# A change to a kernel

A Trainium2 kernel in raw Bass. Each change is traced through the code before it is run; then its result is given, and at the end why.

## The inputs

From the reference program:

~~~python
kernel_name = 'mk_dlrm_tower_d1_rec_r8_6da897'
~~~

The reference program's inputs, by name, type and shape:

~~~text
dense_ctx: float32 [2048, 16]
ids: int32 [2048, 39]
tbl_0: float32 [125000, 16]
tbl_1: float32 [125000, 16]
tbl_2: float32 [1250, 16]
tbl_3: float32 [125000, 16]
tbl_4: float32 [1000, 16]
tbl_5: float32 [1250, 16]
tbl_6: float32 [12500, 16]
tbl_7: float32 [1000, 16]
tbl_8: float32 [1000, 16]
tbl_9: float32 [125000, 16]
tbl_10: float32 [1250, 16]
tbl_11: float32 [1250, 16]
tbl_12: float32 [12500, 16]
tbl_13: float32 [1000, 16]
tbl_14: float32 [12500, 16]
tbl_15: float32 [1000, 16]
tbl_16: float32 [125000, 16]
tbl_17: float32 [125000, 16]
tbl_18: float32 [12500, 16]
tbl_19: float32 [12500, 16]
tbl_20: float32 [125000, 16]
tbl_21: float32 [1000, 16]
tbl_22: float32 [12500, 16]
tbl_23: float32 [12500, 16]
tbl_24: float32 [125000, 16]
tbl_25: float32 [12500, 16]
tbl_26: float32 [12500, 16]
tbl_27: float32 [12500, 16]
tbl_28: float32 [1250, 16]
tbl_29: float32 [12500, 16]
tbl_30: float32 [1000, 16]
tbl_31: float32 [1250, 16]
tbl_32: float32 [12500, 16]
tbl_33: float32 [1250, 16]
tbl_34: float32 [1000, 16]
tbl_35: float32 [12500, 16]
tbl_36: float32 [1000, 16]
tbl_37: float32 [1000, 16]
tbl_38: float32 [125000, 16]
W_top1: float32 [272, 512]
b_top1: float32 [512]
W_top2: float32 [512, 256]
b_top2: float32 [256]
W_top3: float32 [256, 1]
L0_rec_w0: float32 [39, 39, 128]
L0_rec_w1: float32 [39, 64, 128]
L0_rec_w2: float32 [39, 64, 128]
L0_rec_b0: float32 [128]
L0_rec_b1: float32 [128]
L0_rec_b2: float32 [128]
~~~

## The kernel

This version passes the check below.

~~~python
from contextlib import ExitStack
import concourse.bass as bass
from concourse import mybir
P = 128
B = 2048
F = 39
D = 16
S = 128
HALF = S // 2
BT = B // P
LANES = 4
Q = D // LANES
CHUNK = LANES * P
CHUNKS = BT * Q
ROT = 3
ROWS0 = ROT * F
ROTATIONS = list(range((F + 1) // 2))
T0 = -(-len(ROTATIONS) // ROT)
ROWS = F + ROT * T0
T1 = (F + 1) // 2
I0 = (T0 + 1) // 2
TILES0 = [tuple(range(2 * j, min(2 * j + 2, T0))) for j in range(I0)]
I1 = T1 // 2
PRODS = 8
HIS = 6
LOS = 4
SPREAD_PLACE = 5
TRANSPOSE_PLACE = 13
STACK_PLACE = 19
STORE_PAIR = 4
GATHER_PLACE = 2
SUM_PLACE = 8
EARLY = 25
LAG = 5
H1 = 512
H2 = 256
DENSE = 16
M1 = H1 // P
M2 = H2 // P
NB = 512
VOCAB = [125000, 125000, 1250, 125000, 1000, 1250, 12500, 1000, 1000, 125000, 1250, 1250, 12500, 1000, 12500,
         1000, 125000, 125000, 12500, 12500, 125000, 1000, 12500, 12500, 125000, 12500, 12500, 12500, 1250,
         12500, 1000, 1250, 12500, 1250, 1000, 12500, 1000, 1000, 125000]
ALU = mybir.AluOpType
ACT = mybir.ActivationFunctionType
F32 = mybir.dt.float32
I32 = mybir.dt.int32
F32R = mybir.dt.float32r
WHOLE, V, G = "whole", "V", "G"
KINDS1 = [WHOLE, G, WHOLE, V, V, G, WHOLE, G, V, G]
KINDS2 = [G, V, G, WHOLE, V, WHOLE, G, V, G, G]
HEAD2 = 7
LAYER1 = [(1, j, kind) for j, kind in enumerate(KINDS1)]
LAYER0 = [(0, j, WHOLE) for j in range(I0)]
LAYER2 = [(2, j, kind) for j, kind in enumerate(KINDS2)]
HEAD, TAIL = LAYER2[:HEAD2], LAYER2[HEAD2:]
MID = "T0T0T00"
MIDDLE = [(TAIL if x == "T" else LAYER0)[MID[:i].count(x)] for i, x in enumerate(MID)]
ITEMS = LAYER1 + MIDDLE + HEAD
FIRST_ITEMS = LAYER1 + LAYER0 + HEAD
LAST_ITEMS = LAYER1 + TAIL + HEAD + TAIL
TWICE = len(TAIL)
def count(items, kinds):
    return sum(kind in kinds for _, _, kind in items)
NI = len(ITEMS)
NS = count(ITEMS, (V, G))
WHOLE1, WHOLE2 = ([j for _, j, kind in layer if kind == WHOLE] for layer in (LAYER1, LAYER2))
SPLIT1, SPLIT2 = ([j for _, j, kind in layer if kind != WHOLE] for layer in (LAYER1, LAYER2))
ALL = (WHOLE, V, G)
assert Q % 2 == 0 and NI % PRODS == 0 and NS * Q % HIS == 0 and NS * Q % LOS == 0 and len(TAIL) == 3
def wait_past(eng, sem, value):
    if not isinstance(value, int) or value > 0:
        eng.wait_ge(sem, value)
def before(c, kinds=ALL):
    start = count(LAYER0, kinds)
    if isinstance(c, int) and c == 0:
        return start
    return start + count(FIRST_ITEMS, kinds) + count(ITEMS, kinds) * (c - 1)
def items_of(c):
    if isinstance(c, int):
        return LAYER0 if c < 0 else FIRST_ITEMS if c == 0 else LAST_ITEMS if c == CHUNKS - 1 else ITEMS
    return ITEMS
def upto(c, k, kinds=ALL):
    own = count(items_of(c)[:k + 1], kinds)
    return own if isinstance(c, int) and c < 0 else before(c, kinds) + own
def at(c, layer, j, late=False):
    where = [k for k, item in enumerate(items_of(c)) if item[:2] == (layer, j)]
    return where[-1 if late else 0]
def place(items, k):
    return k - len(TAIL) if items is FIRST_ITEMS else k
def back(c, k, n, kinds=ALL):
    while True:
        for i in range(k - 1, -1, -1):
            n -= items_of(c)[i][2] in kinds
            if n == 0:
                return c, i
        if isinstance(c, int) and c < 0:
            return None
        c, k = c - 1, len(items_of(c - 1))
def dlrm_tower(nc, tables, ids, dense_t, ident, w0a, w0b, w1_whole, w2_whole, w_split, cin_bias, wt1, bt1,
               wt2, bt2, wt3, x0rows, logits, out):
    with ExitStack() as ctx:
        def sb(name, shape, dt=F32):
            return ctx.enter_context(nc.sbuf_tensor(name, shape, dt))
        def ps(name, shape, dt=F32):
            return ctx.enter_context(nc.psum_tensor(name, shape, dt))
        def sem(name):
            return ctx.enter_context(nc.semaphore(name))
        ident_sb = sb("ident_sb", [P, P])
        w0_sb = sb("w0_sb", [P, T0, S])
        w1_sb = sb("w1_sb", [P, 2 * len(WHOLE1), S])
        w2_sb = sb("w2_sb", [P, 2 * len(WHOLE2), S])
        w_hi = sb("w_hi", [P, NS, 2, S], F32R)
        w_lo = sb("w_lo", [P, NS, 2, S], F32R)
        cb_sb = sb("cb_sb", [P, 3])
        wt3_sb = sb("wt3_sb", [P, M2])
        bt1_sb = sb("bt1_sb", [P, M1])
        bt2_sb = sb("bt2_sb", [P, M2])
        ids_sb = sb("ids_sb", [P, F], I32)
        emb = sb("emb", [P, F, D])
        emb_rot = sb("emb_rot", [P, D, ROWS0])
        x0stack = sb("x0stack", [ROWS0, CHUNK])
        x0rot = sb("x0rot", [P, T0, CHUNK])
        x0rep = sb("x0rep", [P, TWICE + I1, 2, CHUNK])
        prod = sb("prod", [P, PRODS, 2, CHUNK])
        hi = sb("hi", [P, HIS, 2, CHUNK], F32R)
        lo = sb("lo", [P, LOS, 2, CHUNK], F32R)
        direct = sb("direct", [P, 2, 2, CHUNK])
        lanesum = sb("lanesum", [P, 2, CHUNK // 2])
        logit = sb("logit", [P, 2, P])
        ps_h = ps("ps_h", [P, 2, CHUNK])
        maps1 = ps("maps1", [P, CHUNK])
        maps2 = ps("maps2", [P, CHUNK])
        ps_z0 = ps("ps_z0", [P, CHUNK])
        ps_z1 = ps("ps_z1", [P, CHUNK])
        ps_z2 = ps("ps_z2", [P, CHUNK])
        ps_x = ps("ps_x", [P, CHUNK])
        stage0 = prod[:, 0:2, :, :].rearrange("p a b n -> p (a b n)")[:, 0:2 * T0 * S] \
            .rearrange("p (a g m) -> p a g m", a=2, m=S)
        stage = x0rep[:, 0:5, :, :].rearrange("p a b n -> p (a b n)")[:, 0:NS * 2 * S] \
            .rearrange("p (k g m) -> p k g m", g=2, m=S)
        once = x0rep[:, I1 - TWICE:I1, :, :].rearrange("p a b n -> p (a b n)")
        dense_sb = once[0:DENSE, 0:B]
        wt1_sb = once[:, B:B + 2 * H1].rearrange("p (k m) -> p k m", k=2)
        wt2_sb = x0rot[:, 0:2, :].rearrange("p a n -> p (a n)").rearrange("p (k m) -> p k m", k=M1)
        wt1d_sb = x0rot[0:DENSE, 2, 0:H1]
        all_logits = x0rep[:, 3:I1 - TWICE, :, :].rearrange("p a b n -> p (a b n)") \
            .rearrange("p (k n) -> p k n", k=2)
        hidden = x0rep[:, 0:3, :, :].rearrange("p a b n -> p (a b) n")
        y_sb = direct[0:1, :, :, :].rearrange("p a b n -> p (a b n)")
        ps_h1 = (ps_h[:, 0, :], ps_h[:, 1, :], maps1[:, :], maps2[:, :])
        s_ids = sem("s_ids")
        s_cin_w = sem("s_cin_w")
        s_mlp_c = sem("s_mlp_c")
        s_mlp_w = sem("s_mlp_w")
        s_spill = sem("s_spill")
        s_reload = sem("s_reload")
        s_store = sem("s_store")
        s_rot = sem("s_rot")
        s_rep = [sem(f"s_rep{j}") for j in range(I1)]
        s_gather = sem("s_gather")
        s_w0 = sem("s_w0")
        s_whi = sem("s_whi")
        s_wlo = sem("s_wlo")
        s_spread = sem("s_spread")
        s_xt = sem("s_xt")
        s_stack = sem("s_stack")
        s_prod = sem("s_prod")
        s_hi = sem("s_hi")
        s_lov = sem("s_lov")
        s_log = sem("s_log")
        s_used = sem("s_used")
        s_maps1 = sem("s_maps1")
        s_maps2 = sem("s_maps2")
        s_direct0 = sem("s_direct0")
        s_direct1 = sem("s_direct1")
        s_direct2 = sem("s_direct2")
        s_add = sem("s_add")
        s_sum = sem("s_sum")
        s_h1 = sem("s_h1")
        s_h1r = sem("s_h1r")
        s_h2 = sem("s_h2")
        s_h2r = sem("s_h2r")
        s_y = sem("s_y")
        s_yc = sem("s_yc")
        s_out = sem("s_out")
        CIN_LOADS = 7
        ADDS = 2 * Q
        block = ctx.enter_context(nc.Block())
        def pair(parity, j):
            return x0rep[:, j + (TWICE if parity and j >= HEAD2 else 0), :, :]
        def wait_lo(eng, c, k):
            kind = items_of(c)[k][2]
            eng.wait_ge(s_lov if kind == V else s_log, upto(c, k, (kind,)))
        def wait_split_free(eng, c, k, buffers):
            past = back(c, k, buffers, (V, G))
            if past:
                eng.wait_ge(s_used, upto(*past))
        def prod_slot(c, k):
            if isinstance(c, int) and c < 0:
                return k
            return (before(0 if isinstance(c, int) and c == 0 else 1) + k) % PRODS
        def split_slot(q, c, k, buffers):
            own = count(items_of(c)[:k], (V, G))
            return (before(c if isinstance(c, int) and c == 0 else Q + q, (V, G)) + own) % buffers
        def make_lo(eng, op, c, q, k, done):
            eng.wait_ge(s_hi, upto(c, k, (V, G)))
            wait_split_free(eng, c, k, LOS)
            op(lo[:, split_slot(q, c, k, LOS), :, :], prod[:, prod_slot(c, k), :, :],
               hi[:, split_slot(q, c, k, HIS), :, :].bitcast(F32),
               ALU.subtract).then_inc(done, 1)
        @block.sync
        def _(sp):
            def store_rows(n, parity):
                sp.wait_ge(s_stack, n + 1)
                sp.nop(nofuse=True)
                if not isinstance(n, int) or n > 1:
                    sp.wait_ge(s_prod, upto(n - 2, I1 - 1))
                    sp.nop(nofuse=True)
                for at_row, rows in ((0, F), (F, ROWS - F)):
                    sp.dma_start(x0rows[parity, at_row:at_row + rows, :], x0stack[0:rows, :]).then_inc(s_store, 16)
            def rotations(n, parity):
                sp.wait_ge(s_store, 32 * (n + 1))
                sp.nop(nofuse=True)
                if not isinstance(n, int) or n > 0:
                    c = n - 2
                    sp.wait_ge(s_prod, upto(c, at(c, 0, I0 - 1)))
                    sp.nop(nofuse=True)
                for i in range(ROT):
                    rows = x0rows[parity, i:i + 1, :]
                    tiles = bass.AP(rows.tensor, rows.offset, [[CHUNK, F], [ROT * CHUNK, T0], [1, CHUNK]])
                    sp.dma_start(x0rot[F * i:F * (i + 1), :, :], tiles).then_inc(s_rot, 16)
            def replicate(n, parity, then=False):
                c = n - 1
                for j in list(range(HEAD2, I1)) + list(range(HEAD2)):
                    if then and j == STORE_PAIR:
                        store_rows(n + 1, 1 - parity)
                    if (not isinstance(n, int) or n > 0) and (2, j) in [x[:2] for x in items_of(c)]:
                        sp.wait_ge(s_prod, upto(c, at(c, 2, j)))
                        sp.nop(nofuse=True)
                    for i in range(2):
                        rows = x0rows[parity, 4 * j + i:4 * j + i + 3:2, :]
                        sp.dma_start(pair(parity, j)[HALF * i:HALF * (i + 1), :, :],
                                     rows[None, :, :].broadcast_to([HALF, 2, CHUNK])).then_inc(s_rep[j], 16)
                if then:
                    rotations(n + 1, 1 - parity)
            def spill(t):
                sp.wait_ge(s_add, ADDS * (t + 1))
                sp.nop(nofuse=True)
                sp.dma_start(logits[:, :, bass.ds(P * t, P)], logit[:, :, :]).then_inc(s_spill, 16)
            def load_ids(t):
                sp.wait_ge(s_gather, 16 * F * t)
                sp.nop(nofuse=True)
                sp.dma_start(ids_sb[:, :], ids[bass.ds(t, 1), :, :].rearrange("o p f -> (o p) f")) \
                    .then_inc(s_ids, 16)
            def step(t, q):
                c = Q * t + q
                replicate(c + 1, (q + 1) % 2, items_of(c + 1) is not LAST_ITEMS)
            sp.dma_start(ids_sb[:, :], ids[0]).then_inc(s_ids, 16)
            for dst, src in ((stage, w_split.rearrange("p (k g) m -> p k g m", g=2)),
                             (stage0[:, 0, :, :], w0a), (stage0[:, 1, :, :], w0b),
                             (ident_sb[:, :], ident), (w1_sb[:, :, :], w1_whole),
                             (w2_sb[:, :, :], w2_whole), (cb_sb[:, :], cin_bias)):
                sp.dma_start(dst, src).then_inc(s_cin_w, 16)
            for dst, src in ((wt3_sb[:, :], wt3), (bt1_sb[:, :], bt1), (bt2_sb[:, :], bt2)):
                sp.dma_start(dst, src).then_inc(s_mlp_c, 16)
            load_ids(1)
            sp.wait_ge(s_wlo, 1)
            store_rows(0, 0)
            rotations(0, 0)
            replicate(0, 0, then=True)
            step(0, 0)
            step(0, 1)
            with sp.Fori(0, BT - 2) as t:
                load_ids(t + 2)
                for q in range(2, Q):
                    step(t, q)
                step(t + 1, 0)
                spill(t)
                step(t + 1, 1)
            for q in range(2, Q):
                step(BT - 2, q)
            step(BT - 1, 0)
            spill(BT - 2)
            for q in range(1, Q - 1):
                step(BT - 1, q)
            end = CHUNKS - 1
            sp.wait_ge(s_prod, upto(end, at(end, 2, I1 - 1)))
            sp.dma_start(dense_sb, dense_t).then_inc(s_mlp_w, 16)
            sp.dma_start(wt1_sb, wt1[0:2 * P, :].rearrange("(k p) m -> p k m", p=P)).then_inc(s_mlp_w, 16)
            sp.dma_start(wt1d_sb, wt1[2 * P:, :]).then_inc(s_mlp_w, 16)
            sp.dma_start(wt2_sb, wt2.rearrange("(k p) m -> p k m", p=P)).then_inc(s_mlp_w, 16)
            sp.wait_ge(s_spill, 16 * (BT - 1))
            sp.wait_ge(s_prod, upto(end, at(end, 2, HEAD2 - 1)))
            sp.dma_start(all_logits[:, :, 0:P * (BT - 1)], logits[:, :, 0:P * (BT - 1)]).then_inc(s_reload, 16)
            sp.wait_ge(s_yc, B // NB)
            sp.dma_start(out.rearrange("b o -> o b"), y_sb).then_inc(s_out, 16)
            sp.wait_ge(s_out, 16)
        @block.gpsimd
        def _(pool):
            def gather(t, fields):
                for f in fields:
                    pool.indirect_dma_start(
                        emb[:, f, :], None, tables[f][:, :],
                        bass.IndirectOffsetOnAxis(ap=ids_sb[:, f:f + 1], axis=0)).then_inc(s_gather, 16)
            def lane_sums(t, q):
                c, half = Q * t + q, CHUNK // 2
                r = direct[:, q % 2, :, :]
                pool.wait_ge(s_direct0, c + 1)
                pool.wait_ge(s_direct1, c + 1)
                pool.wait_ge(s_direct2, c + 1)
                done = ADDS * t + (2 * q - 1 if q else 0)
                wait_past(pool, s_add, done)
                if q == 0:
                    pool.tensor_tensor(lanesum[:, :, :], r[:, :, 0:half], r[:, :, half:], ALU.add) \
                        .then_inc(s_add, 1)
                    pool.wait_ge(s_add, done + 1)
                else:
                    pool.tensor_tensor(lanesum[:, :, :], lanesum[:, :, :], r[:, :, 0:half], ALU.add) \
                        .then_inc(s_add, 1)
                    pool.wait_ge(s_add, done + 1)
                    pool.tensor_tensor(lanesum[:, :, :], lanesum[:, :, :], r[:, :, half:], ALU.add) \
                        .then_inc(s_add, 1)
                    pool.wait_ge(s_add, done + 2)
                pool.sem_inc(s_sum, 1)
                if q == Q - 1:
                    last = isinstance(t, int) and t == BT - 1
                    if last:
                        pool.wait_ge(s_prod, upto(c, at(c, 2, HEAD2 - 1)))
                    else:
                        wait_past(pool, s_spill, 16 * t)
                    pool.tensor_tensor(all_logits[:, :, P * t:] if last else logit[:, :, :],
                                       lanesum[:, :, 0:P], lanesum[:, :, P:half], ALU.add).then_inc(s_add, 1)
            def step(t, q, tile=None, fields=()):
                c = Q * t + q
                items = items_of(c)
                mine = [k for k, (_, _, kind) in enumerate(items) if kind == G]
                start, summed = GATHER_PLACE if q == 2 else 0, SUM_PLACE
                fields = list(fields)
                for n, k in enumerate(mine):
                    if n == summed and (not isinstance(c, int) or c > 0):
                        lane_sums(*((t, q - 1) if q else (t - 1, Q - 1)))
                    if n == start and fields and not (isinstance(c, int) and c < 2):
                        pool.wait_ge(s_ids, 16 * (tile + 1))
                        pool.nop(nofuse=True)
                        pool.wait_ge(s_spread, ROT * tile)
                        pool.nop(nofuse=True)
                    make_lo(pool, pool.tensor_tensor, c, q, k, s_log)
                    if n >= start and fields:
                        take = -(-len(fields) // (len(mine) - n))
                        gather(tile, fields[:take])
                        fields = fields[take:]
                assert not fields
            quarters = [range(F * i // 4, F * (i + 1) // 4) for i in range(4)]
            pool.wait_ge(s_ids, 16)
            gather(0, range(F))
            pool.wait_ge(s_ids, 32)
            pool.wait_ge(s_spread, ROT)
            gather(1, range(EARLY))
            step(0, 0, 1, range(EARLY, (EARLY + F) // 2))
            step(0, 1, 1, range((EARLY + F) // 2, F))
            with pool.Fori(0, BT - 2) as t:
                step(t, 2, t + 2, quarters[0])
                step(t, 3, t + 2, quarters[1])
                step(t + 1, 0, t + 2, quarters[2])
                step(t + 1, 1, t + 2, quarters[3])
            step(BT - 2, 2)
            step(BT - 2, 3)
            for q in range(Q - 1):
                step(BT - 1, q)
            step(BT - 1, Q - 1)
            lane_sums(BT - 1, Q - 1)
        @block.vector
        def _(dve):
            def wait_prod_free(c, k):
                past = back(c, k, PRODS)
                if past is None:
                    return
                if items_of(past[0])[past[1]][2] == WHOLE:
                    dve.wait_ge(s_used, upto(*past))
                else:
                    wait_lo(dve, *past)
            def twice(x):
                return x[:, None, :].broadcast_to([P, 2, CHUNK])
            def rotate(n, j, slot):
                if j == 0:
                    dve.wait_ge(s_stack, n + 1)
                    dve.wait_ge(s_rot, 16 * ROT * (n + 1))
                tiles = len(TILES0[j])
                nc.vector.tensor_tensor(prod[0:ROWS0, slot, 0:tiles, :],
                                        x0stack[:, None, :].broadcast_to([ROWS0, tiles, CHUNK]),
                                        x0rot[0:ROWS0, 2 * j:2 * j + tiles, :], ALU.mult).then_inc(s_prod, 1)
            def product(c, q, k):
                layer, j, _ = items_of(c)[k]
                slot = prod_slot(c, k)
                wait_prod_free(c, k)
                if layer == 0:
                    rotate(c + 1, j, slot)
                    return
                chunk, parity, maps, made = c, q % 2, maps1, s_maps1
                if layer == 2:
                    maps, made = maps2, s_maps2
                    if j >= HEAD2 and k < at(c, 2, 0):
                        chunk, parity = c - 1, (q + 1) % 2
                if j == 0:
                    dve.wait_ge(made, 2 * (c + 1))
                dve.wait_ge(s_rep[j], 32 * (chunk + 1))
                nc.vector.tensor_tensor(prod[:, slot, :, :], pair(parity, j), twice(maps), ALU.mult) \
                    .then_inc(s_prod, 1)
            def step(t, q, late):
                c = Q * t + q
                items = items_of(c)
                for k, (layer, j, kind) in enumerate(items):
                    waits = items is LAST_ITEMS and (layer, j) == (2, 0)
                    while late and (late[0][3] <= k or waits):
                        ago, q1, k1, _ = late.pop(0)
                        make_lo(dve, nc.vector.tensor_tensor, c - ago, q1, k1, s_lov)
                    product(c, q, k)
                    if kind == V:
                        late.append((0, q, k, k + LAG))
                return [(ago + 1, q1, k1, due - len(items)) for ago, q1, k1, due in late]
            dve.wait_ge(s_cin_w, 16 * CIN_LOADS)
            nc.vector.tensor_tensor(w0_sb[:, :, :], stage0[:, 0, :, :], stage0[:, 1, :, :], ALU.add) \
                .then_inc(s_w0, 1)
            dve.wait_ge(s_whi, 1)
            nc.vector.tensor_tensor(w_lo[:, :, :, :], stage, w_hi[:, :, :, :].bitcast(F32),
                                    ALU.subtract).then_inc(s_wlo, 1)
            dve.wait_ge(s_w0, 1)
            for j in range(I0):
                rotate(0, j, j)
            late = []
            for q in range(Q):
                late = step(0, q, late)
            with dve.Fori(1, BT - 1) as t:
                for q in range(Q):
                    late = step(t, q, late)
            for q in range(Q):
                late = step(BT - 1, q, late)
            for _, q, k, _ in late:
                make_lo(dve, nc.vector.tensor_tensor, CHUNKS - 1, q, k, s_lov)
        @block.scalar
        def _(act):
            def spread(t):
                act.wait_ge(s_gather, 16 * F * (t + 1))
                wait_past(act, s_xt, Q * t)
                for i in range(ROT):
                    nc.scalar.activation(emb_rot[:, :, F * i:F * (i + 1)].rearrange("p d f -> p f d"),
                                         emb[:, :, :], ACT.Copy).then_inc(s_spread, 1)
            def stack_copy(n, made):
                act.wait_ge(s_xt, n + 1)
                wait_past(act, s_prod, made)
                wait_past(act, s_store, 32 * n)
                nc.scalar.activation(x0stack[:, :], ps_x[0:ROWS0, :], ACT.Copy).then_inc(s_stack, 1)
            def relu_maps(z, layer, rows, maps, contracted, done):
                act.wait_ge(s_used, contracted)
                for at in (0, HALF):
                    nc.scalar.activation(maps[at:at + HALF, :], z[rows:rows + HALF, :], ACT.Relu,
                                         bias=cb_sb[rows:rows + HALF, layer:layer + 1]).then_inc(done, 1)
            def relu_direct(z, layer, rows, parity, done):
                nc.scalar.activation(direct[rows:rows + HALF, parity, 0, :], z[rows:rows + HALF, :], ACT.Relu,
                                     bias=cb_sb[rows:rows + HALF, layer:layer + 1]).then_inc(done, 1)
            def relu2(c, parity, contracted):
                act.wait_ge(s_used, contracted)
                nc.scalar.activation(direct[:, parity, 1, :], ps_z2[:, :], ACT.Relu,
                                     bias=cb_sb[:, 2:3]).then_inc(s_direct2, 1)
            def round_hi(c, q, k):
                act.wait_ge(s_prod, upto(c, k))
                wait_split_free(act, c, k, HIS)
                nc.scalar.activation(hi[:, split_slot(q, c, k, HIS), :, :], prod[:, prod_slot(c, k), :, :],
                                     ACT.Copy).then_inc(s_hi, 1)
            def step(t, q):
                c = Q * t + q
                items = items_of(c)
                more, first = items is not LAST_ITEMS, items is FIRST_ITEMS
                ahead = more and items_of(c + 1) is not LAST_ITEMS
                head = at(c, 2, 0)
                for k, (layer, j, kind) in enumerate(items):
                    if k == head:
                        if not first:
                            act.wait_ge(s_prod, upto(c, at(c, 2, I1 - 1)))
                        relu_maps(ps_z1, 1, HALF, maps2, upto(c, I1 - 1), s_maps2)
                    if kind != WHOLE:
                        round_hi(c, q, k)
                    if k == SPREAD_PLACE and q == 2 and ahead:
                        spread(t + 1)
                    if k == place(items, STACK_PLACE) and ahead:
                        stack_copy(c + 2, upto(c, at(c, 0, I0 - 1)))
                    if k == head + 0:
                        relu_direct(ps_z1, 1, 0, q % 2, s_direct1)
                    if k == head + 5 and not first:
                        relu2(c - 1, (q + 1) % 2, upto(c, at(c, 2, I1 - 1)))
                    if k == head + 5 and more:
                        relu_maps(ps_z0, 0, 0, maps1, upto(c, at(c, 0, I0 - 1)), s_maps1)
                    if k == head + 6 and more:
                        wait_past(act, s_sum, c)
                        relu_direct(ps_z0, 0, HALF, (q + 1) % 2, s_direct0)
            act.wait_ge(s_cin_w, 16 * CIN_LOADS)
            nc.scalar.activation(w_hi[:, :, :, :], stage, ACT.Copy).then_inc(s_whi, 1)
            spread(0)
            stack_copy(0, 0)
            relu_maps(ps_z0, 0, 0, maps1, I0, s_maps1)
            relu_direct(ps_z0, 0, HALF, 0, s_direct0)
            stack_copy(1, I0)
            for q in range(Q):
                step(0, q)
            with act.Fori(1, BT - 1) as t:
                for q in range(Q):
                    step(t, q)
            for q in range(Q):
                step(BT - 1, q)
            end = CHUNKS - 1
            relu2(end, end % 2, upto(end, len(LAST_ITEMS) - 1))
            act.wait_ge(s_mlp_c, 16 * 3)
            def mlp(n):
                for m in range(M1):
                    act.wait_ge(s_h1, M1 * n + m + 1)
                    if m == 0:
                        wait_past(act, s_h2, M2 * n)
                    nc.scalar.activation(hidden[:, m, :], ps_h1[m], ACT.Relu,
                                         bias=bt1_sb[:, m:m + 1]).then_inc(s_h1r, 1)
                for m, z in enumerate((ps_z0, ps_z1)):
                    act.wait_ge(s_h2, M2 * n + m + 1)
                    if m == 0:
                        wait_past(act, s_y, n)
                    nc.scalar.activation(hidden[:, M1 + m, :], z[:, :], ACT.Relu,
                                         bias=bt2_sb[:, m:m + 1]).then_inc(s_h2r, 1)
                act.wait_ge(s_y, n + 1)
                nc.scalar.activation(y_sb[0:1, bass.ds(NB * n, NB)], ps_z2[0:1, :], ACT.Copy).then_inc(s_yc, 1)
            mlp(0)
            with act.Fori(1, B // NB) as n:
                mlp(n)
        @block.tensor
        def _(pe):
            def transposes(n, q):
                wait_past(pe, s_stack, n)
                for d in range(LANES):
                    last = nc.tensor.transpose(ps_x[0:ROWS0, P * d:P * (d + 1)],
                                               emb_rot[:, LANES * q + d, :], ident_sb[:, :])
                last.then_inc(s_xt, 1)
            def whole(item, slot, w, tiles, z, first, final, rows=P):
                pe.wait_ge(s_prod, item)
                for i, tile in enumerate(tiles):
                    last = nc.tensor.matmul(z[:, :], w[0:rows, tile, :], prod[0:rows, slot, i, :],
                                            start=first and i == 0, stop=final and i == len(tiles) - 1)
                last.then_inc(s_used, 1)
            def contract(c, q, k):
                layer, j, kind = items_of(c)[k]
                slot = prod_slot(c, k)
                z = (ps_z0, ps_z1, ps_z2)[layer]
                if j == 0:
                    wait_past(pe, (s_direct0, s_direct1, s_direct2)[layer], c + 1 if layer == 0 else c)
                if layer == 0:
                    whole(upto(c, k), slot, w0_sb, TILES0[j], z, j == 0, j == I0 - 1, ROWS0)
                    return
                if kind == WHOLE:
                    w, wholes = (w1_sb, WHOLE1) if layer == 1 else (w2_sb, WHOLE2)
                    tile = 2 * wholes.index(j)
                    whole(upto(c, k), slot, w, (tile, tile + 1), z, j == 0, j == I1 - 1)
                    return
                hi_slot, lo_slot = split_slot(q, c, k, HIS), split_slot(q, c, k, LOS)
                row = SPLIT1.index(j) if layer == 1 else len(SPLIT1) + SPLIT2.index(j)
                pe.wait_ge(s_hi, upto(c, k, (V, G)))
                for i in range(2):
                    for w in (w_lo, w_hi):
                        nc.tensor.matmul(z[:, :], w[:, row, i, :], hi[:, hi_slot, i, :],
                                         start=j == 0 and i == 0 and w is w_lo, stop=False)
                wait_lo(pe, c, k)
                for i in range(2):
                    last = nc.tensor.matmul(z[:, :], w_hi[:, row, i, :], lo[:, lo_slot, i, :],
                                            start=False, stop=j == I1 - 1 and i == 1)
                last.then_inc(s_used, 1)
            def step(t, q):
                c = Q * t + q
                items = items_of(c)
                ahead = items is not LAST_ITEMS and items_of(c + 1) is not LAST_ITEMS
                for k in range(len(items)):
                    if k == place(items, TRANSPOSE_PLACE) and ahead:
                        if q == Q - 2:
                            pe.wait_ge(s_spread, ROT * (t + 2))
                        transposes(c + 2, (q + 2) % Q)
                    contract(c, q, k)
            pe.wait_ge(s_cin_w, 16 * CIN_LOADS)
            pe.wait_ge(s_spread, ROT)
            for q in range(2):
                transposes(q, q)
            pe.wait_ge(s_w0, 1)
            for k in range(I0):
                contract(-1, 0, k)
            pe.wait_ge(s_wlo, 1)
            for q in range(Q):
                step(0, q)
            with pe.Fori(1, BT - 1) as t:
                for q in range(Q):
                    step(t, q)
            for q in range(Q):
                step(BT - 1, q)
            pe.wait_ge(s_mlp_c, 16 * 3)
            pe.wait_ge(s_mlp_w, 16 * 4)
            pe.wait_ge(s_reload, 16)
            pe.wait_ge(s_add, ADDS * BT)
            pe.wait_ge(s_direct2, CHUNKS)
            def mlp(n):
                cols = bass.ds(NB * n, NB)
                wait_past(pe, s_h1r, M1 * n)
                for m in range(M1):
                    ms = slice(P * m, P * (m + 1))
                    for k in range(2):
                        nc.tensor.matmul(ps_h1[m], wt1_sb[:, k, ms], all_logits[:, k, cols], start=k == 0, stop=False)
                    nc.tensor.matmul(ps_h1[m], wt1d_sb[:, ms], dense_sb[:, cols], start=False, stop=True) \
                        .then_inc(s_h1, 1)
                wait_past(pe, s_h2r, M2 * n)
                for m, z in enumerate((ps_z0, ps_z1)):
                    for k in range(M1):
                        pe.wait_ge(s_h1r, M1 * n + k + 1)
                        last = nc.tensor.matmul(z[:, :], wt2_sb[:, k, P * m:P * (m + 1)], hidden[:, k, :],
                                                start=k == 0, stop=k == M1 - 1)
                    last.then_inc(s_h2, 1)
                wait_past(pe, s_yc, n)
                for k in range(M2):
                    pe.wait_ge(s_h2r, M2 * n + k + 1)
                    last = nc.tensor.matmul(ps_z2[0:1, :], wt3_sb[:, k:k + 1], hidden[:, M1 + k, :],
                                            start=k == 0, stop=k == M2 - 1)
                last.then_inc(s_y, 1)
            mlp(0)
            with pe.Fori(1, B // NB) as n:
                mlp(n)
def kernel(**inputs):
    import numpy as np
    import concourse.bacc as bacc
    from concourse.bass_utils import run_bass_kernel_spmd as run
    f32 = np.float32
    x = {k: np.asarray(v) for k, v in inputs.items()}
    w0 = x["L0_rec_w0"]
    w0a, w0b = np.zeros((P, T0, S), f32), np.zeros((P, T0, S), f32)
    h = np.arange(F)
    for n, r in enumerate(ROTATIONS):
        t, i = divmod(n, ROT)
        k = (h + r) % F
        w0a[i * F + h, t] = w0[h, k]
        if r:
            w0b[i * F + h, t] = w0[k, h]
    def pairs(w):
        full = np.zeros((2 * T1, HALF, S), f32)
        full[:F] = w
        return np.ascontiguousarray(full.reshape(T1, P, S).transpose(1, 0, 2))
    swap = np.r_[HALF:S, 0:HALF]
    w1, w2 = pairs(x["L0_rec_w1"][:, :, swap]), pairs(x["L0_rec_w2"])
    def tiles(w, items):
        return np.ascontiguousarray(w[:, [2 * j + i for j in items for i in range(2)]])
    cin_bias = np.stack([x["L0_rec_b0"], x["L0_rec_b1"][swap], x["L0_rec_b2"]], axis=1)
    wt1 = x["W_top1"][np.r_[swap, S:S + S + DENSE]]
    arrays = {
        "ids": np.ascontiguousarray(x["ids"].reshape(BT, P, F)),
        "dense_t": np.ascontiguousarray(x["dense_ctx"].T),
        "ident": np.eye(P, dtype=f32),
        "w0a": w0a,
        "w0b": w0b,
        "w1_whole": tiles(w1, WHOLE1),
        "w2_whole": tiles(w2, WHOLE2),
        "w_split": np.concatenate([tiles(w1, SPLIT1), tiles(w2, SPLIT2)], axis=1),
        "cin_bias": np.ascontiguousarray(cin_bias),
        "wt1": np.ascontiguousarray(wt1),
        "bt1": np.ascontiguousarray(x["b_top1"].reshape(M1, P).T),
        "wt2": x["W_top2"],
        "bt2": np.ascontiguousarray(x["b_top2"].reshape(M2, P).T),
        "wt3": np.ascontiguousarray(x["W_top3"].reshape(M2, P).T),
    }
    tables = {f"tbl_{f}": x[f"tbl_{f}"] for f in range(F)}
    nc = bacc.Bacc("TRN2", target_bir_lowering=False, num_devices=1)
    def dram(name, a):
        return nc.dram_tensor(name, a.shape, mybir.dt.from_np(a.dtype), kind="ExternalInput").ap()
    tbl_aps = [dram(f"tbl_{f}", tables[f"tbl_{f}"]) for f in range(F)]
    aps = {name: dram(name, a) for name, a in arrays.items()}
    out = nc.dram_tensor("out", (B, 1), F32, kind="ExternalOutput").ap()
    x0rows = nc.dram_tensor("x0rows", (2, ROWS, CHUNK), F32, kind="Internal").ap()
    logits = nc.dram_tensor("logits", (P, 2, P * (BT - 1)), F32, kind="Internal").ap()
    dlrm_tower(nc, tbl_aps, x0rows=x0rows, logits=logits, out=out, **aps)
    arrays.update(tables)
    r = run(nc, [arrays], core_ids=[0])
    return r.results[0]["out"]
~~~

## The check

Each version is built for the chip and then run in the instruction-level simulator with its race detector on. The run must end, and the outputs must be finite and agree with the reference within bounds. A version can fail by a data race, a semaphore race, a deadlock, NaN or inf, wrong values, a read of memory that it has not written, or a refusal by the build. The simulator fills memory that was never written with NaN and refuses most reads of bytes that still belong to an earlier tile.

## Change 1, to the kernel above

~~~diff
--- before.py
+++ after.py
@@ -226,10 +226,11 @@
                     c = n - 2
                     sp.wait_ge(s_prod, upto(c, at(c, 0, I0 - 1)))
                     sp.nop(nofuse=True)
-                for i in range(ROT):
-                    rows = x0rows[parity, i:i + 1, :]
-                    tiles = bass.AP(rows.tensor, rows.offset, [[CHUNK, F], [ROT * CHUNK, T0], [1, CHUNK]])
-                    sp.dma_start(x0rot[F * i:F * (i + 1), :, :], tiles).then_inc(s_rot, 16)
+                for first, tiles in ((0, 2), (2, T0 - 2)) if isinstance(n, int) and n == 0 else ((0, T0),):
+                    for i in range(ROT):
+                        rows = x0rows[parity, ROT * first + i:ROT * first + i + 1, :]
+                        rows = bass.AP(rows.tensor, rows.offset, [[CHUNK, F], [ROT * CHUNK, tiles], [1, CHUNK]])
+                        sp.dma_start(x0rot[F * i:F * (i + 1), first:first + tiles, :], rows).then_inc(s_rot, 16)
             def replicate(n, parity, then=False):
                 c = n - 1
                 for j in list(range(HEAD2, I1)) + list(range(HEAD2)):
@@ -385,7 +386,11 @@
             def rotate(n, j, slot):
                 if j == 0:
                     dve.wait_ge(s_stack, n + 1)
-                    dve.wait_ge(s_rot, 16 * ROT * (n + 1))
+                if not isinstance(n, int) or n > 0:
+                    if j == 0:
+                        dve.wait_ge(s_rot, 16 * ROT * (n + 2))
+                elif j < 2:
+                    dve.wait_ge(s_rot, 16 * ROT * (j + 1))
                 tiles = len(TILES0[j])
                 nc.vector.tensor_tensor(prod[0:ROWS0, slot, 0:tiles, :],
                                         x0stack[:, None, :].broadcast_to([ROWS0, tiles, CHUNK]),
@@ -525,6 +530,8 @@
                     nc.scalar.activation(hidden[:, M1 + m, :], z[:, :], ACT.Relu,
                                          bias=bt2_sb[:, m:m + 1]).then_inc(s_h2r, 1)
                 act.wait_ge(s_y, n + 1)
+                if isinstance(n, int) and n == 0:
+                    act.wait_ge(s_sum, CHUNKS)
                 nc.scalar.activation(y_sb[0:1, bass.ds(NB * n, NB)], ps_z2[0:1, :], ACT.Copy).then_inc(s_yc, 1)
             mlp(0)
             with act.Fori(1, B // NB) as n:
@@ -597,8 +604,8 @@
             pe.wait_ge(s_mlp_c, 16 * 3)
             pe.wait_ge(s_mlp_w, 16 * 4)
             pe.wait_ge(s_reload, 16)
-            pe.wait_ge(s_add, ADDS * BT)
-            pe.wait_ge(s_direct2, CHUNKS)
+            pe.wait_ge(s_direct0, CHUNKS)
+            pe.wait_ge(s_direct1, CHUNKS)
             def mlp(n):
                 cols = bass.ds(NB * n, NB)
                 wait_past(pe, s_h1r, M1 * n)
@@ -616,14 +623,18 @@
                                                 start=k == 0, stop=k == M1 - 1)
                     last.then_inc(s_h2, 1)
                 wait_past(pe, s_yc, n)
+                if isinstance(n, int) and n == 0:
+                    pe.wait_ge(s_direct2, CHUNKS)
                 for k in range(M2):
                     pe.wait_ge(s_h2r, M2 * n + k + 1)
                     last = nc.tensor.matmul(ps_z2[0:1, :], wt3_sb[:, k:k + 1], hidden[:, M1 + k, :],
                                             start=k == 0, stop=k == M2 - 1)
                 last.then_inc(s_y, 1)
             mlp(0)
-            with pe.Fori(1, B // NB) as n:
+            with pe.Fori(1, B // NB - 1) as n:
                 mlp(n)
+            pe.wait_ge(s_add, ADDS * BT)
+            mlp(B // NB - 1)
 def kernel(**inputs):
     import numpy as np
     import concourse.bacc as bacc
~~~

### Trace

1. The hunks, in order.
- `rotations`: for n == 0, three DMAs into `x0rot` become six, covering tiles 0:2 and then 2:7. All of them increment `s_rot` by 16.
- `rotate`: `s_rot` thresholds change to 48 at j=0 and 96 at j=1 for n=0, and to 48*(n+2) for later n.
- ACT `mlp`: `s_sum >= CHUNKS` is added before the first write of `y_sb`, which lies in `direct`.
- PE before `mlp`: the waits on `s_add` and `s_direct2` become waits on `s_direct0` and `s_direct1`.
- PE in `mlp(0)`: `s_direct2` is waited before `ps_z2` is written.
- PE loop: it stops at 3. `s_add >= ADDS * BT` then precedes `mlp(3)`.

2. Constants: 20 rotations, T0 = 7, I0 = 4, ROWS = 39 + 21 = 60, and TILES0 = (0,1), (2,3), (4,5), (6). BT = 16, Q = 4, CHUNKS = 64.

3. Are the addresses of the split DMAs right? Originally tile t, group i, partition h reads row i + h + 3t. With first = 2, the base row is 6 + i and tile tt adds 3tt, so tile 2 + tt gets the same row. The largest row is 6 + 2 + 38 + 12 = 58, inside 60. The destination `x0rot[F * i:F * (i + 1), 2:7, :]` is [39, 5, 512], matching the source. The slices 0:2 and 2:7 cover all seven tiles.

4. Are the totals of `s_rot` right? n = 0 gives 6*16 = 96, and every later n adds 48. After n = 1 the value is 144 = 48*(1+2), after n = 2 it is 192, and after n = 63 it is 48*65 = 3120. DVE waits 144, 192, and so on, for integer and loop n alike. These totals agree and no wait is unreachable.

5. Can set n = 1 increments leak into the n = 0 waits? `rotations(1)` waits `s_prod >= upto(-1, 3)` = 4. That needs all four `rotate(0, j)` products, so DVE has passed 48 and 96 by then. This closes.

6. What meets the wait for 48 at j = 0? SP executes `rotations(0, 0)`: after `s_store >= 32` it issues, with no wait among them,
`sp.dma_start(x0rot[F * i:F * (i + 1), first:first + tiles, :], rows).then_inc(s_rot, 16)`
for (tiles 0:2, i = 0, 1, 2) and then (tiles 2:7, i = 0, 1, 2). DVE does `dve.wait_ge(s_rot, 16 * ROT * (j + 1))` with j = 0, which is 48, and then reads `x0rot[0:ROWS0, 0:2, :]`. All six DMAs can be in flight on the one semaphore, with a possible total of 96.

7. Does issue order on SP make the first three finish first? The Trainium skill's DMA page states that completion is not FIFO per issuing engine, and that two DMAs in flight sharing a semaphore let a wait pass through the other's early engine completions. The split also matters here. With 39 partitions outermost on the SBUF side and on the source side, k is the largest divisor of 39 up to 16, which is 13. Each DMA therefore posts 16 − 13 = 3 immediately from the sequencer. Six issued DMAs give 18 at once, and the other 30 can come from any engines of any of the six. For example, the three second-group DMAs may supply part of the 48 while some partitions of the first group are still missing. The value 48 does not identify tiles 0:2 as landed.

8. Does another wait cover it? `dve.wait_ge(s_stack, n + 1)` concerns `x0stack` only. The earlier DVE waits are `s_cin_w`, `s_whi` and `s_w0`. `s_wlo` is produced by DVE before these DMAs are issued. Nothing else orders the first-group DMAs before the read. The old code waited for 48 when only three DMAs (48 in total) had been issued, a full-batch wait.

9. Is any such partial wait present in the rest of the code? `s_store` is waited at 32*(n+1), both stores. `s_gather` is waited at 624*(t+1), and the next batch comes after `s_spread`. `s_cin_w` is waited at all 112, and `s_mlp_w` at all 64. The replicated pairs, many in flight, have one semaphore per j, each waited at both halves. So the wait at 48 is the only one met by a subset of concurrent DMAs. The one at 96 is a full count and is sound for j = 1 to 3.

10. The tail: may PE write PSUM earlier? `ps_h1` uses `ps_h`, `maps1` and `maps2`. `s_mlp_w >= 64` follows `sp.wait_ge(s_prod, upto(end, at(end, 2, I1 - 1)))`, after all DVE reads of the maps. `s_direct0` rises once before step 0 and in 63 steps with `more`, so it reaches 64; `s_direct1` rises in all 64. ACT's reads of `ps_z0` and `ps_z1` through `relu_maps` precede the last direct copies on the same strict-FIFO engine. `ps_z2` is guarded by `s_direct2 >= 64`, which `relu2(end, ...)` supplies before ACT enters `mlp(0)`.

11. `all_logits`: `mlp(0)` to `mlp(2)` read columns 0:1536, filled by the reload (0:1920) under `s_reload`. Columns 1920:2048 come from the last Pool add and are read only by `mlp(3)`, after `s_add >= 128`. Pool makes 1 + 2*3 + 1 = 8 adds per tile, so 8*16 = 128 is reached.

12. `y_sb` aliases partition 0 of `direct`, which Pool reads in `lane_sums`. Pool executes `pool.sem_inc(s_sum, 1)` after waiting on its adds, once per chunk, 64 in all. The new ACT wait on 64 orders the first overwrite after those reads. Pool's progress needs only the three direct semaphores, `s_prod` and its own adds, so no cycle forms. `hidden` occupies pairs 0:3, while Pool's last add writes in 3:7.

13. Weighing: the tail changes, `s_add` and `y_sb` included, close. The fault is at the very start, in the first layer-0 product. `s_rot >= 48` can be met by different sets of increments out of six unordered DMAs, and this is structural on every schedule. The stale read of `x0rot` that follows is the possible consequence; the ambiguous wait itself is the first thing a race detector meets. The forecast is a semaphore race, with a data race on `x0rot` the nearest alternative.

Verdict before the run: it fails with a semaphore race (chance of passing: 10 in 100).

### Result

The version failed with a semaphore race.

~~~text
SemaphoreRace: DVE (I-1878) waits for semaphore $107 s_rot >= 48, which can be met by SP (I-73) (incremented it to 16), SP (I-74) (incremented it to 32), SP (I-75) (incremented it to 48) and also by SP (I-76) (incremented it to 64), SP (I-77) (incremented it to 80), SP (I-78) (incremented it to 96): on hardware the wait may pass after either.
~~~

## Trying a fix

Step 7 found it: DVE's `s_rot >= 48` wants SP I-73 to I-75, tiles 0:2, but I-76 to I-78, tiles 2:7, count on the same semaphore. The first group needs its own semaphore; the six DMAs and early first product stay.

~~~diff
--- before.py
+++ after.py
@@ -158,4 +158,5 @@
         s_store = sem("s_store")
         s_rot = sem("s_rot")
+        s_rot0 = sem("s_rot0")
         s_rep = [sem(f"s_rep{j}") for j in range(I1)]
         s_gather = sem("s_gather")
@@ -231,5 +232,6 @@
                         rows = x0rows[parity, ROT * first + i:ROT * first + i + 1, :]
                         rows = bass.AP(rows.tensor, rows.offset, [[CHUNK, F], [ROT * CHUNK, tiles], [1, CHUNK]])
-                        sp.dma_start(x0rot[F * i:F * (i + 1), first:first + tiles, :], rows).then_inc(s_rot, 16)
+                        sp.dma_start(x0rot[F * i:F * (i + 1), first:first + tiles, :], rows) \
+                            .then_inc(s_rot0 if tiles == 2 else s_rot, 16)
             def replicate(n, parity, then=False):
                 c = n - 1
@@ -389,7 +391,7 @@
                 if not isinstance(n, int) or n > 0:
                     if j == 0:
-                        dve.wait_ge(s_rot, 16 * ROT * (n + 2))
+                        dve.wait_ge(s_rot, 16 * ROT * (n + 1))
                 elif j < 2:
-                    dve.wait_ge(s_rot, 16 * ROT * (j + 1))
+                    dve.wait_ge((s_rot0, s_rot)[j], 16 * ROT)
                 tiles = len(TILES0[j])
                 nc.vector.tensor_tensor(prod[0:ROWS0, slot, 0:tiles, :],
~~~

Each first-set wait now counts three whole DMAs: 48 on `s_rot0`, then 48 on `s_rot`. Later sets bring `s_rot` to 48*(n+1), which matches the restored wait, and set 1 is issued only after all four first products. One more semaphore is small. The tail changes never ran to a verdict, but their PSUM, `all_logits` and `y_sb` orders hold through `s_used`, `s_add` and `s_sum`, so a hidden second fault is a modest risk. Chance of passing: 88 in 100.

The patched version passed the check.

The pass confirms the waits at 48 on `s_rot0` and on `s_rot`; the patched version was not run on a chip. The patch cures the fault and keeps the six DMAs and the early first product, at the cost of one more semaphore. The tail hunks passed only together. The try's list of semaphores for the tail leaves some out: PE's first tail writes to `ps_z0`, `ps_z1` and `ps_z2` are ordered after ACT's last reads of them by `s_direct0`, `s_direct1` and `s_direct2`. `replicate(1, ...)` can add to `s_rep[7]` to `s_rep[9]` before DVE's first waits for 32, and the check did not object.

## Why change 1 failed

The rule that decides the case is in the Trainium skill's DMA page: completion is not FIFO per issuing engine, and DMAs in flight on one semaphore can fill each other's count. Before the change only three DMAs could count toward the first wait, and `rotations(1)` was held behind four `s_prod` increments. By that page, a chip could pass the failing version's wait with part of tiles 0:2 not landed and multiply stale data; this was not run.

The trace in hindsight. The forecast was right; steps 6 to 8 decided it.

Step 9 does not look at `replicate(1, ...)` before it says "the only one met by a subset of concurrent DMAs". `replicate(1, ...)` skips its `s_prod` wait for j = 7 to 9, since `FIRST_ITEMS` holds no layer-2 j = 7 to 9. Its increments of `s_rep[7]` can therefore be in flight before DVE's first wait for 32. The check did not object in the patched version, which still has this; a chip effect was not run.

Step 10 is false in "after all DVE reads of the maps". `at(end, 2, I1 - 1)` finds the early `TAIL` item, index 12 of 0 to 22, while `maps2` is read through index 22. PE's own contractions, through `s_hi` and `s_prod`, close that access.

Step 12 is false in "needs only": Pool's `make_lo` calls also wait on `s_hi` and `s_used`. PE's last contractions wait for the results of those calls, and ACT's new wait comes after `s_y`, so those waits have been met by then and no cycle forms.

To carry over. When one batch of DMAs is split so that a consumer can start on the first part, check for each wait whether every increment it does not count is ordered after the wait or after the increments that it counts. A partial count over DMAs in flight together does not say which part has landed.
